# A change to a kernel

A Trainium2 kernel in raw Bass. Each change is traced through the code before it is run; then its result is given, and at the end why.

## The inputs

From the reference program:

~~~python
kernel_name = 'mk_perceiver_d2_seqx_r4_350da2'
~~~

The reference program's inputs, by name, type and shape:

~~~text
x: float32 [16, 64, 256]
ctx_1024: float32 [16, 1601, 256]
L0_xattn_wq: float32 [256, 256]
L0_xattn_bq: float32 [256]
L0_xattn_wk: float32 [256, 256]
L0_xattn_bk: float32 [256]
L0_xattn_wv: float32 [256, 256]
L0_xattn_bv: float32 [256]
L0_xattn_wo: float32 [256, 256]
L0_xattn_bo: float32 [256]
L0_attn_context: float32 [2, 512, 192]
L0_attn_Wq: float32 [256, 1024]
L0_attn_Wk: float32 [192, 1024]
L0_attn_Wv: float32 [192, 1024]
L0_attn_Wout: float32 [1024, 256]
L0_attn_bout: float32 [256]
L0_ffn_gate_w1: float32 [256, 256]
L0_ffn_gate_b1: float32 [256]
L0_ffn_gate_w2: float32 [8, 256]
L0_ffn_gate_b2: float32 [8]
L0_ffn_W1: float32 [1024, 256]
L0_ffn_b1: float32 [1024]
L0_ffn_W2: float32 [256, 1024]
L0_ffn_b2: float32 [256]
L0_ffn_TW1: float32 [8, 1024, 256]
L0_ffn_Tb1: float32 [8, 1024]
L0_ffn_TW2: float32 [8, 256, 1024]
L0_ffn_Tb2: float32 [8, 256]
L1_xattn_Wq: float32 [256, 256]
L1_xattn_bq: float32 [256]
L1_xattn_Wk: float32 [16, 256]
L1_xattn_bk: float32 [16]
L1_xattn_Wv: float32 [16, 256]
L1_xattn_bv: float32 [16]
L1_xattn_Wo: float32 [256, 256]
L1_xattn_bo: float32 [256]
L1_attn_Wq: float32 [256, 256]
L1_attn_bq: float32 [256]
L1_attn_Wk: float32 [256, 256]
L1_attn_bk: float32 [256]
L1_attn_Wv: float32 [256, 256]
L1_attn_bv: float32 [256]
L1_attn_Wo: float32 [256, 256]
L1_attn_bo: float32 [256]
L1_attn_slopes: float32 [16]
L1_ffn_ln1_w: float32 [256]
L1_ffn_ln2_w: float32 [256]
L1_ffn_Wq: float32 [256, 256]
L1_ffn_Wk: float32 [256, 64]
L1_ffn_Wv: float32 [256, 64]
L1_ffn_Wo: float32 [256, 256]
L1_ffn_Wr: float32 [256, 8]
L1_ffn_Wg: float32 [8, 256, 512]
L1_ffn_Wu: float32 [8, 256, 512]
L1_ffn_Wd: float32 [8, 512, 256]
~~~

## The kernel

This version passes the check below. Parts that the changes do not touch are left out, as marked.

~~~python
from contextlib import ExitStack, contextmanager
import numpy as np
import concourse.bass as bass
from concourse import mybir
F32 = mybir.dt.float32
I32 = mybir.dt.int32
ALU = mybir.AluOpType
ACT = mybir.ActivationFunctionType
AX = mybir.AxisListType.X
P = 128
BATCH, SEQ, DIM = 16, 64, 256
TOKENS = BATCH * SEQ
TILES = TOKENS // P
CHUNKS = DIM // P
BANK = 512
HALVES = TOKENS // BANK
HEADS, HEAD_DIM = 16, 16
PAIRS = HEADS // 2
GROUP_PAIRS = 4
GROUPS = 2
GROUP_HEADS = 8
KEYS = 1601
KEY_TILES = -(-KEYS // P)
KEYS_PADDED = KEY_TILES * P
LAST_KEYS = KEYS - (KEY_TILES - 1) * P
LN_EPS = 1e-5
# ... lines 27 to 29 left out
        self.nc, self.dram = nc, dram
        self.counted = []
# ... lines 32 to 35 left out
        numbers, self.counted = sorted(self.counted), []
# ... lines 37 to 42 left out
    def sbuf(self, stack, name, shape, dtype=F32):
        return stack.enter_context(self.nc.sbuf_tensor(name, shape, dtype))
    def banks(self, stack, name, n):
        return stack.enter_context(self.nc.psum_tensor(name, [P, n, BANK], F32))
    def sem(self, stack, name):
        semaphore = stack.enter_context(self.nc.semaphore(name))
        self.counted.append(semaphore.num)
        return semaphore
def norm_block(core, name, src, dst, dst_t, centered, feature_scale=None, loads=(), fills=(), again=None, bulk=None, moments_ready=False,
               tasks=(), copies=(), copies_after=0, pool_program=None, task_loads=0):
    nc = core.nc
    rounds = 1 if again is None else 2
    last_rows = dst if again is None else again
    with ExitStack() as stack:
        stats, moments = core.stats, core.moments
        units = 2
        spread = [core.sbuf(stack, f"{name}_spread{i}", [P, 3, TILES]) for i in range(rounds)]
        rstd = [core.sbuf(stack, f"{name}_rstd{i}", [P, TILES]) for i in range(rounds)]
        turned = core.banks(stack, f"{name}_turned", 4)
        loaded = core.sem(stack, f"{name}_loaded")
        tasks_loaded = core.sem(stack, f"{name}_tasks_loaded")
        sums_done = core.sem(stack, f"{name}_sums_done")
        aggregated = core.sem(stack, f"{name}_aggregated")
        own_step = core.sem(stack, f"{name}_own_step")
        spread_ready = core.sem(stack, f"{name}_spread_ready")
        root_ready = core.sem(stack, f"{name}_root_ready")
        first_rows_ready = core.sem(stack, f"{name}_first_rows_ready")
        rows_ready = core.sem(stack, f"{name}_rows_ready")
        turned_ready = core.sem(stack, f"{name}_turned_ready")
        turned_moved = core.sem(stack, f"{name}_turned_moved")
        products_ready = core.sem(stack, f"{name}_products_ready")
        moved = {on: core.sem(stack, f"{name}_moved_{on}") for on in ("dve", "act")}
        copied = core.sem(stack, f"{name}_copied")
        psum = core.banks(stack, f"{name}_psum", 2 * units) if tasks else None
        def moved_count(on, n):
            return sum(task[2] == on for task in tasks[:n])
        def unit(i):
            return psum[:, 2 * (i % units):2 * (i % units) + 2, :]
        with core.block() as block:
# ... lines 82 to 99 left out
            def _(pool):
                for tile, value in fills:
                    nc.gpsimd.memset(tile, value)
                if pool_program is not None:
                    pool.wait_ge(loaded, 16 * (len(loads) - task_loads))
                    pool_program(pool)
# ... lines 106 to 108 left out
                def step(ins):
                    steps[0] += 1
                    ins.then_inc(own_step, 1)
                    dve.wait_ge(own_step, steps[0])
                def inverse_root(i):
                    dve.wait_ge(root_ready, i + 1)
                    step(nc.vector.reciprocal(spread[i][:, 2], spread[i][:, 1]))
                    step(nc.vector.tensor_tensor(spread[i][:, 2], spread[i][:, 2], spread[i][:, 0], ALU.mult))
                    step(nc.vector.tensor_tensor(spread[i][:, 2], spread[i][:, 2], spread[i][:, 1], ALU.add))
                    step(nc.vector.tensor_scalar(spread[i][:, 2], spread[i][:, 2], 0.5, None, ALU.mult))
                    step(nc.vector.reciprocal(rstd[i][:], spread[i][:, 2]))
# ... lines 120 to 158 left out
            def _(pe):
# ... lines 160 to 170 left out
                for i, (products, _, on) in enumerate(tasks):
# ... lines 172 to 178 left out
                    last.then_inc(products_ready, 1)
            @block.scalar
            def _(act):
                for i in range(rounds):
                    act.wait_ge(spread_ready, i + 1)
                    nc.scalar.activation(spread[i][:, 1], spread[i][:, 0], ACT.Sqrt).then_inc(root_ready, 1)
                for half in range(HALVES):
                    act.wait_ge(turned_ready, half + 1)
                    for c in range(CHUNKS):
                        scale = 1.0 if feature_scale is None else feature_scale[:, c:c + 1]
                        last = nc.scalar.activation(dst_t[:, c, half * BANK:(half + 1) * BANK],
                                                    turned[:, HALVES * c + half, :], ACT.Copy if feature_scale is None else ACT.Identity,
                                                    scale=scale)
                    last.then_inc(turned_moved, 1)
                if tasks:
                    act.wait_ge(tasks_loaded, 16 * task_loads)
                for i, (_, move, on) in enumerate(tasks):
# ... lines 196 to 201 stand in the diff
    with ExitStack() as stack:
        psum = core.banks(stack, f"{name}_psum", 2 * units)
        products_ready = core.sem(stack, f"{name}_products_ready")
        moved = {on: core.sem(stack, f"{name}_moved_{on}") for on in ("dve", "act")}
        own_step = core.sem(stack, f"{name}_own_step")
        copied = core.sem(stack, f"{name}_copied")
        def moved_count(i):
            return sum(tasks[k][2] == tasks[i][2] for k in range(i + 1))
        with core.block() as block:
            @block.sync
            def _(sp):
                for tile, view in copies:
                    sp.dma_start(tile, view).then_inc(copied, 16)
                if copies:
                    sp.wait_ge(copied, 16 * len(copies))
# ... lines 217 to 219 left out
            def _(pe):
                for i, (products, _, on) in enumerate(tasks):
                    if i >= units:
                        pe.wait_ge(moved[tasks[i - units][2]], moved_count(i - units))
                    u = 2 * (i % units)
                    for part, lhs_t, rhs, start, stop, _ in products:
                        last = nc.tensor.matmul(part(psum[:, u:u + 2, :]), lhs_t, rhs, start=start, stop=stop)
                    last.then_inc(products_ready, 1)
# ... lines 228 to 230 left out
                def step(ins):
                    steps[0] += 1
                    ins.then_inc(own_step, 1)
                    dve.wait_ge(own_step, steps[0])
# ... lines 235 to 239 left out
            def _(act):
                for i, (_, move, on) in enumerate(tasks):
                    if on == "act":
                        act.wait_ge(products_ready, i + 1)
                        move(psum[:, 2 * (i % units):2 * (i % units) + 2, :], None).then_inc(moved["act"], 1)
def feature_products(weights, m, src_t, chunks=CHUNKS, rows=P, cols=P):
# ... lines 246 to 250 left out
    tasks = []
    for weights, m_tiles, src_t, dst, bias, relu in jobs:
        for m in range(m_tiles):
            def move_dve(unit, step, m=m, dst=dst, bias=bias, relu=relu):
                out = dst[:, m, :].rearrange("p (h n) -> p h n", h=HALVES)
                if bias is None:
                    return nc.vector.tensor_copy(out, unit)
                if relu:
                    return nc.vector.tensor_scalar(out, unit, bias[:, m:m + 1], 0.0, ALU.add, ALU.max)
                return nc.vector.tensor_scalar(out, unit, bias[:, m:m + 1], None, ALU.add)
            def move_act(unit, step, m=m, dst=dst, bias=bias, relu=relu):
                out = dst[:, m, :].rearrange("p (h n) -> p h n", h=HALVES)
                func = ACT.Relu if relu else (ACT.Copy if bias is None else ACT.Identity)
                return nc.scalar.activation(out, unit, func, bias=0.0 if bias is None else bias[:, m:m + 1])
# ... lines 265 to 267 left out
def add_projection(core, name, heads_t, chunks, weights, x, limit=None):
    nc = core.nc
    tasks = []
    for t in range(TILES):
        products = [(lambda u: u[:, 0, 0:DIM], heads_t[:, k, t * P:(t + 1) * P], weights[:, k, :],
                     k == 0, k == chunks - 1, 0) for k in range(chunks)]
        def move(unit, step, t=t):
            added = nc.vector.tensor_tensor(x[:, t, :], unit[:, 0, 0:DIM], x[:, t, :], ALU.add)
            if limit is None:
                step(added)
                step(nc.vector.bn_stats(core.stats[:, t, :], x[:, t, :]))
                return nc.vector.bn_aggr(core.moments[:, t, :], core.stats[:, t, :])
            step(added)
            return nc.vector.tensor_scalar(x[:, t, :], x[:, t, :], -limit, limit, ALU.max, ALU.min)
# ... lines 282 to 288 left out
PAIR_ROWS = 2 * HEAD_DIM
def cross_attention(core):
    nc, dram, x = core.nc, core.dram, core.x
# ... lines 292 to 294 left out
        def sb(stack, name, shape, dtype=F32):
            return core.sbuf(stack, f"{layer}_{name}", shape, dtype)
        wo, wk, wv = (sb(outer, n, [P, CHUNKS, DIM]) for n in ("wo", "wk", "wv"))
        w_shared, b_shared = sb(outer, "w_shared", [P, CHUNKS, PAIR_ROWS]), sb(outer, "b_shared", [P, 1])
        bk, bv = sb(outer, "bk", [P, GROUPS]), sb(outer, "bv", [P, GROUPS])
        heads_t = sb(outer, "heads_t", [P, GROUPS, TOKENS])
        bo = sb(outer, "bo", [P, DIM])
        cross_attention_block(core, layer, x, wo, wk, wv, bk, bv, bo, w_shared, b_shared, scratch, heads_t)
        add_projection(core, f"{layer}_out", heads_t, CHUNKS, wo, x)
def cross_attention_block(core, layer, x, wo, wk, wv, bk, bv, bo, w_shared, b_shared, scratch, heads_t):
    nc, dram = core.nc, core.dram
    SCALE = float(HEAD_DIM) ** -0.5
    CHUNKS_PER_GROUP = len(K_STARTS)
# ... lines 308 to 316 left out
    with ExitStack() as stack:
        def sb(name, shape, dtype=F32):
            return core.sbuf(stack, f"{layer}_{name}", shape, dtype)
        def sem(name):
            return core.sem(stack, f"{layer}_{name}")
        def sem_of_both(name):
            both.append(stack.enter_context(nc.semaphore(f"{layer}_{name}")))
# ... lines 324 to 517 left out
                def _(pool):
                    for i in range(2):
                        nc.gpsimd.memset(q_stack[i][:].bitcast(F32), 0.0).then_inc(zeros_ready, 1)
                    for i in range(2):
                        nc.gpsimd.memset(v_shared[i][:, KEY_TILES - 1, :], 0.0).then_inc(zeros_ready, 1)
                    split_parts(pool, 0)
# ... lines 524 to 558 left out
                    def step(ins):
                        steps[0] += 1
                        ins.then_inc(own_step, 1)
                        dve.wait_ge(own_step, steps[0])
# ... lines 563 to 626 left out
        turned = core.banks(stack, f"{layer}_turned", 2)
# ... lines 628 to 643 left out
        turned_ready = sem("turned_ready")
        turned_moved = sem("turned_moved")
# ... lines 646 to 870 left out
    nc, dram, x = core.nc, core.dram, core.x
    with ExitStack() as outer:
        heads_t = core.sbuf(outer, "wide_heads_t", [P, WIDE_HEADS, TOKENS])
# ... lines 874 to 884 left out
                    (tile[h][:], dram[f"L0_attn_{n}"][h]) for h in range(2) for tile, n in ((w_q, "wq"), (w_k, "wk"), (w_v, "wv"))])
# ... lines 886 to 888 left out
    nc, dram, x = core.nc, core.dram, core.x
# ... lines 890 to 894 left out
        def sb(name, shape):
            return core.sbuf(stack, f"wide_{name}", shape)
        def sem(name):
            return core.sem(stack, f"wide_{name}")
        q_t = [sb(f"q_t{i}", [P, TOKENS]) for i in range(2)]
        k_t = [sb(f"k_t{i}", [P, WIDE_KEYS]) for i in range(2)]
# ... lines 901 to 903 left out
        stats = [sb(f"stats{i}", [P, 4]) for i in range(2)]
        scores = [core.banks(stack, f"wide_scores{i}", 2) for i in range(2)]
        turned = core.banks(stack, "wide_turned", 2)
# ... lines 907 to 918 left out
        turned_ready = sem("turned_ready")
        turned_moved = sem("turned_moved")
# ... lines 921 to 938 left out
            def _(pool):
                pool.wait_ge(out_loaded, 32)
                nc.gpsimd.tensor_tensor(x[:], x[:], bout[:].unsqueeze(1).to_broadcast([P, TILES, DIM]), ALU.add)
# ... lines 942 to 970 left out
                def turn(h, t):
                    n = TILES * h + t
                    pe.wait_ge(probs_ready, n + 1)
                    if not (isinstance(h, int) and n == 0):
                        pe.wait_ge(turned_moved, n)
                    for i in range(WIDE_KEY_TILES):
                        last = nc.tensor.transpose(turned[:, i // 4, (i % 4) * P:(i % 4 + 1) * P],
                                                   probs[t % 2][:, i * P:(i + 1) * P], core.ident[:])
                    last.then_inc(turned_ready, 1)
# ... lines 980 to 1088 left out
    nc, dram, x = core.nc, core.dram, core.x
    with ExitStack() as outer:
        def sb(stack, name, shape):
            return core.sbuf(stack, f"ffn_{name}", shape)
        xn_t, gate_t = (sb(outer, n, [P, CHUNKS, TOKENS]) for n in ("xn_t", "gate_t"))
# ... lines 1094 to 1098 left out
            xn = sb(inner, "xn", [P, TILES, DIM])
# ... lines 1100 to 1106 left out
def merged_ffn_block(core, xn_t, gate_t, gate_tiles):
    nc, dram, x = core.nc, core.dram, core.x
    with ExitStack() as stack:
        def sb(name, shape):
            return core.sbuf(stack, f"ffn_{name}", shape)
        def sem(name):
            return core.sem(stack, f"ffn_{name}")
# ... lines 1114 to 1122 left out
        spread = sb("spread", [P, BATCH, SPREAD])
# ... lines 1124 to 1136 left out
        spread_ready = sem("spread_ready")
# ... lines 1138 to 1151 left out
        with core.block() as block:
# ... lines 1153 to 1299 left out
            def _(act):
                act.wait_ge(bias_1_ready, 1)
                for m in range(HIDDEN_TILES):
                    for half in range(HALVES):
                        act.wait_ge(up_done, HALVES * m + half + 1)
                        for i in range(BATCH // HALVES):
                            b = half * (BATCH // HALVES) + i
                            last = nc.scalar.activation(hidden_t[:, m, b * SEQ:(b + 1) * SEQ],
                                                        up_psum[:, half, i * SEQ:(i + 1) * SEQ], ACT.Gelu_apprx_tanh,
                                                        bias=bias_1[:, m, b:b + 1])
                        last.then_inc(hidden_ready, 1)
SPLIT_ROWS = 4 * HEAD_DIM
SHARED_BUFFERS = 3
CHUNKS_OF_KEYS = len(K_STARTS)
def shared_attention(core):
    nc, dram, x = core.nc, core.dram, core.x
    scratch = nc.dram_tensor("q_scratch", [2, CHUNKS, P, TOKENS], F32, kind="Internal").ap()
# ... lines 1317 to 1323 stand in the diff
        k = [sb(outer, f"k{i}", [P, EVEN_KEYS], F32R) for i in range(SHARED_BUFFERS)]
        q = [sb(outer, f"q{i}", [P, HEADS, SEQ], F32R) for i in range(SHARED_BUFFERS)]
        wq, bq = sb(outer, "wq", [P, CHUNKS, DIM]), sb(outer, "bq", [P, CHUNKS])
        norm_block(core, "shared_norm", x, core.hn, core.hn_t, True, moments_ready=True,
                   fills=[(t[SPLIT_ROWS:].bitcast(F32), 0.0) for t in (*k, *q)],
                   loads=[(t[:], dram[f"L1_xattn_{n}"]) for t, n in ((wq, "wq"), (wo, "wo"), (bq, "bq"), (bv, "bv"))]
# ... lines 1330 to 1336 stand in the diff
    RING_UNITS = 2 * PAIRS
    COLUMN_TILES = 4
    TILE_COLS = HEADS * SEQ // COLUMN_TILES
    BUFFERS = SHARED_BUFFERS
# ... lines 1341 to 1345 left out
    with ExitStack() as stack:
        def sb(name, shape, dtype=F32):
            return core.sbuf(stack, f"shared_{name}", shape, dtype)
        def sem(name):
            return core.sem(stack, f"shared_{name}")
# ... lines 1351 to 1356 left out
        rows = sb("rows", [P, 2, COLUMN_TILES, HEAD_DIM])
# ... lines 1358 to 1360 left out
        parts = [core.h[:].rearrange("p t n -> p (t n)").rearrange("p (c n) -> p c n", c=CHUNKS).bitcast(F32R),
                 heads_t[:].bitcast(F32R)]
# ... lines 1363 to 1374 left out
        loaded = [sem(f"loaded{i}") for i in range(BUFFERS)]
# ... lines 1376 to 1387 left out
        rows_ready = sem("rows_ready")
# ... lines 1389 to 1397 left out
        with core.block() as block:
# ... lines 1399 to 1614 left out
            def _(act):
# ... lines 1616 to 1620 left out
                def batch(b):
                    for t in range(KEY_TILES):
# ... lines 1623 to 1626 left out
                        for h in range(2):
                            act.wait_ge(scored, 2 * n + h + 1)
                            nc.scalar.activation(exps[n % 2][0:m, h * BANK:(h + 1) * BANK], scores[0:m, h, :],
                                                 ACT.Exp, scale=SCALE).then_inc(exps_done, 1)
                        if t == MAXIMA_STEP and b + 1 < BATCH:
                            move_maxima(b + 1)
                for i, (m, half) in enumerate(query_units):
                    act.wait_ge(queries_ready, i + 1)
                    nc.scalar.activation(parts[0][:, m, half * BANK:(half + 1) * BANK], ring[:, i, :], ACT.Identity,
                                         bias=bq[:, m:m + 1]).then_inc(high_ready, 1)
                act.wait_ge(v1_loaded, 16)
                nc.scalar.activation(v[:, :, 0:KEY_TILES - 1, 0:HEAD_DIM], v1[:, :, 0:KEY_TILES - 1, :], ACT.Copy)
                nc.scalar.activation(v[0:LAST_KEYS, :, KEY_TILES - 1, 0:HEAD_DIM], v1[0:LAST_KEYS, :, KEY_TILES - 1, :],
                                     ACT.Copy).then_inc(values_placed, 1)
                move_maxima(0)
                for b in range(BATCH):
                    batch(b)
def value_tasks(nc, xn_t, wv, v):
    tasks = []
# ... lines 1646 to 1663 stand in the diff
    VALUE_COLS = HEAD_DIM + 1
    TURNED_HEADS = 256
    with ExitStack() as stack:
        def sb(n, shape):
            return core.sbuf(stack, f"{name}_{n}", shape)
        def sem(n):
            return core.sem(stack, f"{name}_{n}")
# ... lines 1671 to 1677 left out
        turned = core.banks(stack, f"{name}_turned", 2)
# ... lines 1679 to 1686 left out
        turned_ready = sem("turned_ready")
        turned_moved = sem("turned_moved")
        weighed_ready = sem("weighed_ready")
        inverse_ready = sem("inverse_ready")
# ... lines 1691 to 1704 stand in the diff
                    nc.gpsimd.tensor_tensor(core.x[:], core.x[:], out_bias[:].unsqueeze(1).to_broadcast([P, TILES, DIM]), ALU.add)
# ... lines 1706 to 1711 stand in the diff
                        for i in range(2):
                            b = 2 * u + i
                            last = nc.tensor.matmul(scores[u % 2][i * SEQ:(i + 1) * SEQ, g, :].rearrange("p (j k) -> p j k", k=SEQ),
                                                    q_t[:, g, b * SEQ:(b + 1) * SEQ],
                                                    core.k_blocks[:, g, :, b * SEQ:(b + 1) * SEQ], start=True, stop=True,
                                                    skip_group_check=True)
                    last.then_inc(scored, 1)
                def turn(u):
                    for half in range(2):
                        pe.wait_ge(exp_done, 2 * u + half + 1)
                        if u > 0:
                            pe.wait_ge(turned_moved, 2 * (u - 1) + half + 1)
# ... lines 1724 to 1726 left out
                        last.then_inc(turned_ready, 1)
# ... lines 1728 to 1801 left out
            def _(act):
                def exp(u):
# ... lines 1804 to 1811 left out
                    nc.scalar.activation(probs[u % 2][:, GROUP_HEADS:], logits[u % 2][:, GROUP_HEADS:], ACT.Exp,
                                         scale=-1.0).then_inc(exp_done, 1)
                def move_turned(u):
                    for half in range(2):
                        act.wait_ge(turned_ready, 2 * u + half + 1)
                        if u > 0:
                            act.wait_ge(weighed_ready, u)
                        nc.scalar.activation(probs_t[:, half * HALF_PAIRS:(half + 1) * HALF_PAIRS, :].rearrange("p n q -> p (n q)"),
                                             turned[:, half, :], ACT.Copy).then_inc(turned_moved, 1)
                exp(0)
                for u in range(UNITS):
                    if u + 1 < UNITS:
                        exp(u + 1)
                    move_turned(u)
def alibi_attention(core):
    nc, dram, x = core.nc, core.dram, core.x
# ... lines 1828 to 1853 stand in the diff
LIMIT = 100.0
def rotary_tasks(core, name, stack, xn_t, weights, swapped, cos, sin, dst):
# ... lines 1856 to 1875 stand in the diff
    nc, dram, x, h, hn, hn_t = core.nc, core.dram, core.x, core.h, core.hn, core.hn_t
    with ExitStack() as inner:
        def sb(stack, name, shape):
            return core.sbuf(stack, f"moe_{name}", shape)
        wq, wq_swapped, wk, wk_swapped, wv = (
            sb(inner, n, [P, CHUNKS, DIM]) for n in ("wq", "wq_swapped", "wk", "wk_swapped", "wv"))
        cos, sin = sb(inner, "cos", [P, SEQ]), sb(inner, "sin", [P, SEQ])
        causal = sb(inner, "causal", [P, HEADS, SEQ])
# ... lines 1884 to 1901 stand in the diff
        w_in = core.sbuf(stack, "experts_w_in", [P, EXPERTS, 2, CHUNKS, EXPERT_HIDDEN])
        w_out = core.sbuf(stack, "experts_w_out", [P, EXPERTS, EXPERT_TILES, DIM])
        by_slot = core.sbuf(stack, "moe_by_slot", [P, 2, SLOT_TILES])
        sources, targets = (core.sbuf(stack, f"moe_{n}", [P, SLOT_TILES], I32) for n in ("sources", "targets"))
        tile_expert = core.sbuf(stack, "moe_tile_expert", [P, SLOT_TILES], I32)
        weights_loaded = stack.enter_context(nc.semaphore("experts_weights_loaded"))
        choice_block(core, w_in, w_out, weights_loaded, by_slot, sources, targets, tile_expert)
        experts_block(core, w_in, w_out, weights_loaded, by_slot[:, 1, :], sources, targets, tile_expert, out)
def choice_block(core, w_in, w_out, weights_loaded, by_slot, sources, targets, tile_expert):
    nc, dram, h, hn, hn_t, wo, router = core.nc, core.dram, core.h, core.hn, core.hn_t, core.wo, core.router
    heads_t = hn[:].rearrange("p t n -> p (t n)").rearrange("p (c n) -> p c n", c=CHUNKS)
# ... lines 1913 to 1917 left out
        def sb(name, s):
            return core.sbuf(stack, f"router_{name}", s)
        def sem(name):
            return core.sem(stack, f"router_{name}")
        stats, moments = core.stats, core.moments
        spread, rstd = sb("spread", [P, 3, TILES]), sb("rstd", [P, TILES])
# ... lines 1924 to 1937 left out
        turned = [core.banks(stack, f"router_turned{i}", 1) for i in range(2)]
# ... lines 1939 to 1941 left out
        filled = slot_psum[:, 0, 0:2 * SLOT_TILES]
# ... lines 1943 to 1952 left out
        turned_ready = sem("turned_ready")
        turned_moved = sem("turned_moved")
        logits_ready = sem("logits_ready")
        sums_done = sem("sums_done")
        moments_ready = sem("moments_ready")
        spread_ready = sem("spread_ready")
        root_ready = sem("root_ready")
        rstd_ready = sem("rstd_ready")
        rows_ready = sem("rows_ready")
# ... lines 1962 to 1968 left out
        own_step = sem("own_step")
        with core.block() as block:
            @block.sync
            def _(sp):
                sp.dma_start(ranks[:], dram["ranks"]).then_inc(ranks_loaded, 16)
                for e in range(EXPERTS):
                    if e == FIRST_EXPERTS:
                        sp.wait_ge(rows_ready, TILES)
                    sp.dma_start(w_in[:, e], dram["expert_in"][e]).then_inc(weights_loaded, 16)
                    sp.dma_start(w_out[:, e], dram["expert_out"][e]).then_inc(weights_loaded, 16)
# ... lines 1979 to 1987 left out
                def turn(t):
                    pe.wait_ge(h_ready, t + 1)
                    if t >= 2:
                        pe.wait_ge(turned_moved, t - 1)
                    for c in range(CHUNKS):
                        last = nc.tensor.transpose(turned[t % 2][:, 0, c * P:(c + 1) * P], h[:, t, c * P:(c + 1) * P], core.ident[:])
                    last.then_inc(turned_ready, 1)
# ... lines 1995 to 2038 left out
                def step(ins):
                    steps[0] += 1
                    ins.then_inc(own_step, 1)
                    dve.wait_ge(own_step, steps[0])
# ... lines 2043 to 2141 left out
def experts_block(core, w_in, w_out, weights_loaded, shares, sources, targets, tile_expert, out):
    nc, x, h = core.nc, core.x, core.h
    IN_BUFFERS, OUT_BUFFERS = 4, 3
    LAST_UNITS = TILES // 2
    with ExitStack() as stack:
        def sb(name, shape):
            return core.sbuf(stack, f"experts_{name}", shape)
        def sem(name):
            return core.sem(stack, f"experts_{name}")
        rows = [sb(f"rows{i}", [P, DIM]) for i in range(IN_BUFFERS)]
# ... lines 2152 to 2327 left out
def perceiver(nc, dram, out):
    core = Core(nc, dram)
    with ExitStack() as stack:
        core.x = core.sbuf(stack, "x", [P, TILES, DIM])
        core.ident = core.sbuf(stack, "ident", [P, P])
        core.even_head = core.sbuf(stack, "even_head", [P, 1])
        core.stats, core.moments = core.sbuf(stack, "stats", [P, TILES, 6]), core.sbuf(stack, "moments", [P, TILES, 2])
        core.odd_head = core.sbuf(stack, "odd_head", [P, 1])
        core.v1_scratch = nc.dram_tensor("v1_scratch", [BATCH, P, KEY_TILES * HEAD_DIM], F32, kind="Internal").ap()
        core.k1_scratch = nc.dram_tensor("k1_scratch", [BATCH, 2, HEAD_DIM, len(K_STARTS), BANK], F32, kind="Internal").ap()
# ... lines 2338 to 2340 left out
        core.h = core.sbuf(stack, "moe_h", [P, TILES, DIM])
        core.hn, core.hn_t = core.sbuf(stack, "moe_hn", [P, TILES, DIM]), core.sbuf(stack, "moe_hn_t", [P, CHUNKS, TOKENS])
        core.ln1 = core.sbuf(stack, "moe_ln1", [P, CHUNKS])
        core.ln2, core.router = core.sbuf(stack, "moe_ln2", [P, CHUNKS]), core.sbuf(stack, "moe_router", [P, CHUNKS, EXPERTS])
        core.order = core.sbuf(stack, "moe_order", [P, EXPERTS])
        core.wo = core.sbuf(stack, "moe_wo", [P, CHUNKS, DIM])
        core.rows = nc.dram_tensor("moe_rows", [TOKENS, DIM], F32, kind="Internal").ap()
# ... lines 2348 to 2353 stand in the diff
        moe_experts(core, out)
def chunked(w, rows=P):
    k = w.shape[0]
    return w.reshape(k // rows, rows, w.shape[1]).transpose(1, 0, 2)
def column(b):
# ... lines 2359 to 2444 left out
def kernel(**inputs):
# ... lines 2446 to 2449 left out
    dram = {k[3:]: nc.dram_tensor(k, v.shape, mybir.dt.from_np(v.dtype), kind="ExternalInput").ap()
# ... lines 2451 to 2456 left out
~~~

## The check

Each version is built for the chip and then run in the instruction-level simulator with its race detector on. The run must end, and the outputs must be finite and agree with the reference within bounds. A version can fail by a data race, a semaphore race, a deadlock, NaN or inf, wrong values, a read of memory that it has not written, or a refusal by the build. The simulator fills memory that was never written with NaN and refuses most reads of bytes that still belong to an earlier tile.

## Change 1, to the kernel above

~~~diff
--- before.py
+++ after.py
@@ -196,6 +196,185 @@
                     if on == "act":
                         act.wait_ge(products_ready, i + 1)
                         move(unit(i), None).then_inc(moved["act"], 1)
+def joint_block(core, name, heads_t, chunks, weights, dst, dst_t, feature_scale=None, again=None, loads=(), task_loads=0, fills=(),
+                tasks=(), unit_banks=1, turn_after=2, copies=(), keys_copied=None, copies_after=(), pool_program=None):
+    nc, x = core.nc, core.x
+    stats, moments = core.stats, core.moments
+    rounds = 1 if again is None else 2
+    last_rows = dst if again is None else again
+    per_half = TILES // HALVES
+    slots = 4 // unit_banks
+    with ExitStack() as stack:
+        spread = [[core.sbuf(stack, f"{name}_spread{i}{h}", [P, 3, per_half]) for h in range(HALVES)] for i in range(rounds)]
+        rstd = [[core.sbuf(stack, f"{name}_rstd{i}{h}", [P, per_half]) for h in range(HALVES)] for i in range(rounds)]
+        psum = core.banks(stack, f"{name}_psum", 4)
+        turned = core.banks(stack, f"{name}_turned", 4)
+        loaded = core.sem(stack, f"{name}_loaded")
+        tasks_loaded = core.sem(stack, f"{name}_tasks_loaded")
+        row_done = core.sem(stack, f"{name}_row_done")
+        row_added = core.sem(stack, f"{name}_row_added")
+        own_step = core.sem(stack, f"{name}_own_step")
+        spread_ready = [core.sem(stack, f"{name}_spread_ready{i}") for i in range(rounds)]
+        root_ready = [core.sem(stack, f"{name}_root_ready{i}") for i in range(rounds)]
+        rows_ready = core.sem(stack, f"{name}_rows_ready")
+        turned_ready = core.sem(stack, f"{name}_turned_ready")
+        turned_moved = core.sem(stack, f"{name}_turned_moved")
+        products_ready = core.sem(stack, f"{name}_products_ready")
+        moved = {on: core.sem(stack, f"{name}_moved_{on}") for on in ("dve", "act")}
+        def moved_count(on, n):
+            return sum(task[2] == on for task in tasks[:n])
+        def unit(i):
+            return psum[:, unit_banks * (i % slots):unit_banks * (i % slots + 1), :]
+        with core.block() as block:
+            @block.sync
+            def _(sp):
+                for i, (tile, view) in enumerate(loads):
+                    sp.dma_start(tile, view).then_inc(tasks_loaded if i < task_loads else loaded, 16)
+                for half_copies, n in zip(copies, copies_after):
+                    for on in ("dve", "act"):
+                        if moved_count(on, n):
+                            sp.wait_ge(moved[on], moved_count(on, n))
+                    for tile, view in half_copies:
+                        sp.dma_start(tile, view).then_inc(keys_copied, 16)
+                sp.wait_ge(tasks_loaded, 16 * task_loads)
+                if len(loads) > task_loads:
+                    sp.wait_ge(loaded, 16 * (len(loads) - task_loads))
+            @block.gpsimd
+            def _(pool):
+                for tile, value in fills:
+                    nc.gpsimd.memset(tile, value)
+                if pool_program is not None:
+                    pool.wait_ge(loaded, 16 * (len(loads) - task_loads))
+                    pool_program(pool)
+            @block.tensor
+            def _(pe):
+                def turn(half):
+                    for t in range(half * per_half, (half + 1) * per_half):
+                        pe.wait_ge(rows_ready, t + 1)
+                        for c in range(CHUNKS):
+                            last = nc.tensor.transpose(turned[:, HALVES * c + half, (t % per_half) * P:(t % per_half + 1) * P],
+                                                       last_rows[:, t, c * P:(c + 1) * P], core.ident[:])
+                    last.then_inc(turned_ready, 1)
+                def run_task(i):
+                    products, _, _, half = tasks[i]
+                    if i < slots:
+                        pe.wait_ge(row_added, per_half + unit_banks * (i + 1))
+                    else:
+                        on = tasks[i - slots][2]
+                        pe.wait_ge(moved[on], moved_count(on, i - slots + 1))
+                    pe.wait_ge(turned_moved, half + 1)
+                    for part, lhs_t, rhs, start, stop in products:
+                        last = nc.tensor.matmul(part(unit(i)), lhs_t, rhs, start=start, stop=stop)
+                    last.then_inc(products_ready, 1)
+                for t in range(TILES):
+                    if t >= 4:
+                        pe.wait_ge(row_added, t - 3)
+                    for k in range(chunks):
+                        last = nc.tensor.matmul(psum[:, t % 4, 0:DIM], heads_t[:, k, t * P:(t + 1) * P], weights[:, k, :],
+                                                start=k == 0, stop=k == chunks - 1)
+                    last.then_inc(row_done, 1)
+                turn(0)
+                pe.wait_ge(tasks_loaded, 16 * task_loads)
+                for i in range(turn_after):
+                    run_task(i)
+                turn(1)
+                for i in range(turn_after, len(tasks)):
+                    run_task(i)
+            @block.vector
+            def _(dve):
+                steps = [0]
+                def step(ins):
+                    steps[0] += 1
+                    ins.then_inc(own_step, 1)
+                    dve.wait_ge(own_step, steps[0])
+                def inverse_root(i, half):
+                    tile = spread[i][half]
+                    dve.sem_inc(spread_ready[i], 1)
+                    dve.wait_ge(root_ready[i], half + 1)
+                    step(nc.vector.reciprocal(tile[:, 2], tile[:, 1]))
+                    step(nc.vector.tensor_tensor(tile[:, 2], tile[:, 2], tile[:, 0], ALU.mult))
+                    step(nc.vector.tensor_tensor(tile[:, 2], tile[:, 2], tile[:, 1], ALU.add))
+                    step(nc.vector.tensor_scalar(tile[:, 2], tile[:, 2], 0.5, None, ALU.mult))
+                    step(nc.vector.reciprocal(rstd[i][half][:], tile[:, 2]))
+                for half in range(HALVES):
+                    rows = range(half * per_half, (half + 1) * per_half)
+                    variance = moments[:, half * per_half:(half + 1) * per_half, 1]
+                    for t in rows:
+                        dve.wait_ge(row_done, t + 1)
+                        nc.vector.tensor_tensor(x[:, t, :], psum[:, t % 4, 0:DIM], x[:, t, :], ALU.add).then_inc(row_added, 1)
+                        dve.wait_ge(row_added, t + 1)
+                        step(nc.vector.bn_stats(stats[:, t, :], x[:, t, :]))
+                        nc.vector.bn_aggr(moments[:, t, :], stats[:, t, :]).then_inc(own_step, 1)
+                        steps[0] += 1
+                    dve.wait_ge(own_step, steps[0])
+                    step(nc.vector.tensor_scalar(spread[0][half][:, 0], variance, LN_EPS, None, ALU.add))
+                    inverse_root(0, half)
+                    for t in rows:
+                        ins = nc.vector.tensor_scalar(dst[:, t, :], x[:, t, :], moments[:, t, 0:1],
+                                                      rstd[0][half][:, t % per_half:t % per_half + 1], ALU.subtract, ALU.mult)
+                        if again is None:
+                            ins.then_inc(rows_ready, 1)
+                        else:
+                            ins.then_inc(own_step, 1)
+                            steps[0] += 1
+                    if again is not None:
+                        step(nc.vector.tensor_tensor(spread[1][half][:, 0], variance, rstd[0][half][:], ALU.mult))
+                        step(nc.vector.tensor_tensor(spread[1][half][:, 0], spread[1][half][:, 0], rstd[0][half][:], ALU.mult))
+                        step(nc.vector.tensor_scalar(spread[1][half][:, 0], spread[1][half][:, 0], LN_EPS, None, ALU.add))
+                        inverse_root(1, half)
+                        for t in rows:
+                            nc.vector.tensor_scalar(again[:, t, :], dst[:, t, :], rstd[1][half][:, t % per_half:t % per_half + 1],
+                                                    None, ALU.mult).then_inc(rows_ready, 1)
+                dve.wait_ge(tasks_loaded, 16 * task_loads)
+                for i, (_, move, on, _) in enumerate(tasks):
+                    if on == "dve":
+                        dve.wait_ge(products_ready, i + 1)
+                        move(unit(i), step).then_inc(moved["dve"], 1)
+            @block.scalar
+            def _(act):
+                def root(i, half):
+                    act.wait_ge(spread_ready[i], half + 1)
+                    nc.scalar.activation(spread[i][half][:, 1], spread[i][half][:, 0], ACT.Sqrt).then_inc(root_ready[i], 1)
+                def move_turned(half):
+                    act.wait_ge(turned_ready, half + 1)
+                    for c in range(CHUNKS):
+                        scale = 1.0 if feature_scale is None else feature_scale[:, c:c + 1]
+                        last = nc.scalar.activation(dst_t[:, c, half * BANK:(half + 1) * BANK], turned[:, HALVES * c + half, :],
+                                                    ACT.Copy if feature_scale is None else ACT.Identity, scale=scale)
+                    last.then_inc(turned_moved, 1)
+                def run_moves(first, end):
+                    for i in range(first, end):
+                        _, move, on, _ = tasks[i]
+                        if on == "act":
+                            act.wait_ge(products_ready, i + 1)
+                            move(unit(i), None).then_inc(moved["act"], 1)
+                for i in range(rounds):
+                    root(i, 0)
+                move_turned(0)
+                for i in range(rounds):
+                    root(i, 1)
+                act.wait_ge(tasks_loaded, 16 * task_loads)
+                run_moves(0, turn_after)
+                move_turned(1)
+                run_moves(turn_after, len(tasks))
+def half_products(weights, m, src_t, half, chunks=CHUNKS):
+    return [(lambda u: u[:, 0, :], weights[:, k, m * P:(m + 1) * P], src_t[:, k, half * BANK:(half + 1) * BANK],
+             k == 0, k == chunks - 1) for k in range(chunks)]
+def half_tasks(core, weights, src_t, dst, bias, relu, half, engines):
+    nc = core.nc
+    tasks = []
+    for m in range(CHUNKS):
+        def move_dve(unit, step, m=m):
+            out = dst[:, m, half * BANK:(half + 1) * BANK]
+            if relu:
+                return nc.vector.tensor_scalar(out, unit[:, 0, :], bias[:, m:m + 1], 0.0, ALU.add, ALU.max)
+            return nc.vector.tensor_scalar(out, unit[:, 0, :], bias[:, m:m + 1], None, ALU.add)
+        def move_act(unit, step, m=m):
+            return nc.scalar.activation(dst[:, m, half * BANK:(half + 1) * BANK], unit[:, 0, :], ACT.Relu if relu else ACT.Identity,
+                                        bias=bias[:, m:m + 1])
+        on = engines[m % len(engines)]
+        tasks.append((half_products(weights, m, src_t, half), move_dve if on == "dve" else move_act, on, half))
+    return tasks
 def dense_block(core, name, tasks, copies=(), pool_program=None):
     nc = core.nc
     units = 4
@@ -1317,7 +1496,7 @@
     with ExitStack() as outer:
         def sb(stack, name, shape, dtype=F32):
             return core.sbuf(stack, f"shared_{name}", shape, dtype)
-        wo, heads_t = sb(outer, "wo", [P, CHUNKS, DIM]), sb(outer, "heads_t", [P, CHUNKS, TOKENS])
+        wo, heads_t = core.shared_wo, core.heads_t
         bv, bo = sb(outer, "bv", [P, 1]), sb(outer, "bo", [P, DIM])
         v = sb(outer, "v", [P, BATCH, KEY_TILES, 2 * HEAD_DIM])
         v1 = sb(outer, "v1", [P, BATCH, KEY_TILES, HEAD_DIM])
@@ -1330,7 +1509,6 @@
                    + [(bo[:], dram["L1_xattn_bo"].partition_broadcast(P)), (core.ln1[:], dram["L1_ffn_ln1"]),
                       (core.ln2[:], dram["L1_ffn_ln2"])])
         shared_attention_block(core, k, q, wq, bq, v, v1, bv, bo, scratch, heads_t)
-        add_projection(core, "shared_out", heads_t, CHUNKS, wo, x)
 def shared_attention_block(core, k, q, wq, bq, v, v1, bv, bo, scratch, heads_t):
     nc = core.nc
     SCALE = float(HEAD_DIM) ** -0.5
@@ -1646,18 +1824,20 @@
     per_unit = 4
     for b0 in range(0, BATCH, per_unit):
         products = [(lambda u, i=i, e=e: u[e * SEQ:(e + 1) * SEQ, 0, i * P:(i + 1) * P],
-                     xn_t[:, k, (b0 + i) * SEQ:(b0 + i + 1) * SEQ], wv[:, k, e * P:(e + 1) * P], k == 0, k == CHUNKS - 1, b0 * HALVES // BATCH)
+                     xn_t[:, k, (b0 + i) * SEQ:(b0 + i + 1) * SEQ], wv[:, k, e * P:(e + 1) * P], k == 0, k == CHUNKS - 1)
                     for i in range(per_unit) for k in range(CHUNKS) for e in range(2)]
         def move(unit, step, b0=b0):
             return nc.scalar.activation(v[:, b0:b0 + per_unit, :, 0:HEAD_DIM].rearrange("p b n d -> p (b n) d"),
                                         unit[:, 0, :].rearrange("p (n d) -> p n d", d=HEAD_DIM), ACT.Copy)
-        tasks.append((products, move, "act"))
+        tasks.append((products, move, "act", b0 * HALVES // BATCH))
     return tasks
 def key_block_copies(core, k_t):
-    return [(core.k_blocks[j * HEAD_DIM:(j + 1) * HEAD_DIM, :, j, :], k_t[j * HEAD_DIM:(j + 1) * HEAD_DIM, :, :])
-            for j in range(GROUP_HEADS)]
-def self_attention_block(core, name, q_t, v, bias, bv, heads_t, fills=(), out_bias=None):
+    return [[(core.k_blocks[j * HEAD_DIM:(j + 1) * HEAD_DIM, :, j, half * BANK:(half + 1) * BANK],
+              k_t[j * HEAD_DIM:(j + 1) * HEAD_DIM, :, half * BANK:(half + 1) * BANK]) for j in range(GROUP_HEADS)]
+            for half in range(HALVES)]
+def self_attention_block(core, name, q_t, v, bias, bv, heads_t, keys_copied, out_bias=None):
     nc = core.nc
+    core.counted.append(keys_copied.num)
     SCALE = float(HEAD_DIM) ** -0.5
     UNITS = BATCH // 2
     HALF_PAIRS = PAIRS // 2
@@ -1691,14 +1871,10 @@
         mixed_ready = sem("mixed_ready")
         heads_turned_ready = sem("heads_turned_ready")
         heads_ready = sem("heads_ready")
-        filled = sem("filled")
         with core.block() as block:
             @block.sync
             def _(sp):
-                for tile, view in fills:
-                    sp.dma_start(tile, view).then_inc(filled, 16)
-                if fills:
-                    sp.wait_ge(filled, 16 * len(fills))
+                sp.wait_ge(keys_copied, 16 * GROUP_HEADS * HALVES)
             @block.gpsimd
             def _(pool):
                 if out_bias is not None:
@@ -1706,6 +1882,7 @@
             @block.tensor
             def _(pe):
                 def score(u):
+                    pe.wait_ge(keys_copied, 16 * GROUP_HEADS * (u * HALVES // UNITS + 1))
                     if u >= 2:
                         pe.wait_ge(logits_ready, u - 1)
                     for g in range(GROUPS):
@@ -1828,26 +2005,33 @@
     with ExitStack() as stack:
         def sb(name, shape):
             return core.sbuf(stack, f"alibi_{name}", shape)
-        wq, wk, wv, wo = (sb(n, [P, CHUNKS, DIM]) for n in ("wq", "wk", "wv", "wo"))
+        wq, wk, wv = (sb(n, [P, CHUNKS, DIM]) for n in ("wq", "wk", "wv"))
+        wo, heads_t = core.alibi_wo, core.heads_t
         bq, bk, bv = (sb(n, [P, CHUNKS]) for n in ("bq", "bk", "bv"))
         bo = sb("bo", [P, DIM])
         distance, slopes = sb("distance", [P, SEQ]), sb("slopes", [P, HEADS])
         bias = sb("bias", [P, HEADS, SEQ])
         xn, xn_t = sb("xn", [P, TILES, DIM]), sb("xn_t", [P, CHUNKS, TOKENS])
         q_t, k_t = sb("q_t", [P, CHUNKS, TOKENS]), sb("k_t", [P, CHUNKS, TOKENS])
-        v, heads_t = sb("v", [P, BATCH, PAIRS, HEAD_DIM + 1]), sb("heads_t", [P, CHUNKS, TOKENS])
+        v = sb("v", [P, BATCH, PAIRS, HEAD_DIM + 1])
+        keys_copied = stack.enter_context(nc.semaphore("alibi_keys_copied"))
         def make_bias(pool):
             nc.gpsimd.tensor_tensor(bias[:], distance[:].unsqueeze(1).to_broadcast([P, HEADS, SEQ]),
                                     slopes[:].unsqueeze(2).to_broadcast([P, HEADS, SEQ]), ALU.mult)
-        norm_block(core, "alibi_norm", x, xn, xn_t, True, fills=[(v[:, :, :, HEAD_DIM:HEAD_DIM + 1], 1.0)],
-                   loads=[(t[:], dram[f"L1_attn_{n}"]) for t, n in ((wk, "wk"), (bk, "bk"), (wq, "wq"), (bq, "bq"), (wv, "wv"),
-                                                                    (wo, "wo"), (bv, "bv"))]
-                   + [(distance[:], dram["distance"]), (slopes[:], dram["L1_attn_slopes"].partition_broadcast(P)),
-                      (bo[:], dram["L1_attn_bo"].partition_broadcast(P))],
-                   moments_ready=True, tasks=feature_tasks(core, [(wk, CHUNKS, xn_t, k_t, bk, False), (wq, CHUNKS, xn_t, q_t, bq, False)])
-                   + value_tasks(nc, xn_t, wv, v), task_loads=5, copies=key_block_copies(core, k_t), copies_after=CHUNKS, pool_program=make_bias)
-        self_attention_block(core, "alibi", q_t, v, bias, bv, heads_t, [], bo)
-        add_projection(core, "alibi_out", heads_t, CHUNKS, wo, x)
+        tasks = []
+        for half in range(HALVES):
+            tasks += half_tasks(core, wk, xn_t, k_t, bk, False, half, ("act",))
+            tasks += half_tasks(core, wq, xn_t, q_t, bq, False, half, ("act",) if half == 0 else ("dve",))
+            tasks += [task for task in value_tasks(nc, xn_t, wv, v) if task[3] == half]
+        per_half = len(tasks) // HALVES
+        joint_block(core, "alibi_joint", heads_t, CHUNKS, core.shared_wo, xn, xn_t, fills=[(v[:, :, :, HEAD_DIM:HEAD_DIM + 1], 1.0)],
+                    loads=[(t[:], dram[f"L1_attn_{n}"]) for t, n in ((wk, "wk"), (bk, "bk"), (wq, "wq"), (bq, "bq"), (wv, "wv"),
+                                                                     (wo, "wo"), (bv, "bv"))]
+                    + [(distance[:], dram["distance"]), (slopes[:], dram["L1_attn_slopes"].partition_broadcast(P)),
+                       (bo[:], dram["L1_attn_bo"].partition_broadcast(P))],
+                    task_loads=5, tasks=tasks, turn_after=4, copies=key_block_copies(core, k_t), keys_copied=keys_copied,
+                    copies_after=(CHUNKS, per_half + CHUNKS), pool_program=make_bias)
+        self_attention_block(core, "alibi", q_t, v, bias, bv, heads_t, keys_copied, bo)
 EXPERTS = 8
 EXPERT_HIDDEN = 512
 EXPERT_TILES = EXPERT_HIDDEN // P
@@ -1856,20 +2040,20 @@
     nc = core.nc
     parts = [[core.sbuf(stack, f"{name}_part_{n}{i}", [P, BANK // SEQ, SEQ]) for n in ("cos", "sin")] for i in range(2)]
     tasks = []
-    for m in range(CHUNKS):
-        for h in range(HALVES):
+    for h in range(HALVES):
+        for m in range(CHUNKS):
             products = [(lambda u, i=i: u[:, i, :], w[:, k, m * P:(m + 1) * P], xn_t[:, k, h * BANK:(h + 1) * BANK],
-                         k == 0, k == CHUNKS - 1, h) for i, w in enumerate((weights, swapped)) for k in range(CHUNKS)]
+                         k == 0, k == CHUNKS - 1) for i, w in enumerate((weights, swapped)) for k in range(CHUNKS)]
             def move(unit, step, m=m, h=h):
                 views = [unit[:, i, :].rearrange("p (b s) -> p b s", s=SEQ) for i in range(2)]
                 shape = [P, BANK // SEQ, SEQ]
-                part_cos, part_sin = parts[h % 2]
+                part_cos, part_sin = parts[m % 2]
                 nc.vector.tensor_tensor(part_cos[:], views[0], cos[:].unsqueeze(1).to_broadcast(shape), ALU.mult)
                 step(nc.vector.tensor_tensor(part_sin[:], views[1], sin[:].unsqueeze(1).to_broadcast(shape), ALU.mult))
                 last = nc.vector.tensor_tensor(dst[:, m, h * BANK:(h + 1) * BANK].rearrange("p (b s) -> p b s", s=SEQ),
                                                part_cos[:], part_sin[:], ALU.add)
                 return last
-            tasks.append((products, move, "dve"))
+            tasks.append((products, move, "dve", h))
     return tasks
 SLOT_TILES = TOKENS * 2 // P + EXPERTS - 1
 def moe_attention(core):
@@ -1884,18 +2068,21 @@
         q_t, k_t = sb(inner, "q_t", [P, CHUNKS, TOKENS]), sb(inner, "k_t", [P, CHUNKS, TOKENS])
         v = sb(inner, "v", [P, BATCH, PAIRS, HEAD_DIM + 1])
         heads_t = hn[:].rearrange("p t n -> p (t n)").rearrange("p (c n) -> p c n", c=CHUNKS)
-        norm_block(core, "moe_norm", x, h, hn_t, True, core.ln1, again=hn, fills=[(v[:, :, :, HEAD_DIM:HEAD_DIM + 1], 1.0)],
-                   loads=[(t[:], dram[f"L1_ffn_{n}"]) for t, n in (
-                       (wk, "wk"), (wk_swapped, "wk_swapped"))]
-                   + [(cos[:], dram["cos"]), (sin[:], dram["sin"])]
-                   + [(t[:], dram[f"L1_ffn_{n}"]) for t, n in (
-                       (wq, "wq"), (wq_swapped, "wq_swapped"), (wv, "wv"), (core.wo, "wo"), (core.router, "router"))]
-                   + [(causal[:], dram["causal"]), (core.order[:], dram["order"])],
-                   moments_ready=True, task_loads=7,
-                   tasks=rotary_tasks(core, "moe_k", inner, hn_t, wk, wk_swapped, cos, sin, k_t)
-                   + rotary_tasks(core, "moe_q", inner, hn_t, wq, wq_swapped, cos, sin, q_t) + value_tasks(nc, hn_t, wv, v),
-                   copies=key_block_copies(core, k_t), copies_after=CHUNKS * HALVES)
-        self_attention_block(core, "moe_attn", q_t, v, causal, None, heads_t)
+        keys_copied = inner.enter_context(nc.semaphore("moe_keys_copied"))
+        products = (rotary_tasks(core, "moe_k", inner, hn_t, wk, wk_swapped, cos, sin, k_t)
+                    + rotary_tasks(core, "moe_q", inner, hn_t, wq, wq_swapped, cos, sin, q_t) + value_tasks(nc, hn_t, wv, v))
+        tasks = [task for half in range(HALVES) for task in products if task[3] == half]
+        per_half = len(tasks) // HALVES
+        joint_block(core, "moe_joint", core.heads_t, CHUNKS, core.alibi_wo, h, hn_t, core.ln1, again=hn,
+                    fills=[(v[:, :, :, HEAD_DIM:HEAD_DIM + 1], 1.0)],
+                    loads=[(t[:], dram[f"L1_ffn_{n}"]) for t, n in ((wk, "wk"), (wk_swapped, "wk_swapped"))]
+                    + [(cos[:], dram["cos"]), (sin[:], dram["sin"])]
+                    + [(t[:], dram[f"L1_ffn_{n}"]) for t, n in (
+                        (wq, "wq"), (wq_swapped, "wq_swapped"), (wv, "wv"), (core.wo, "wo"), (core.router, "router"))]
+                    + [(causal[:], dram["causal"]), (core.order[:], dram["order"])],
+                    task_loads=7, tasks=tasks, unit_banks=2, turn_after=2, copies=key_block_copies(core, k_t), keys_copied=keys_copied,
+                    copies_after=(CHUNKS, per_half + CHUNKS))
+        self_attention_block(core, "moe_attn", q_t, v, causal, None, heads_t, keys_copied)
 def moe_experts(core, out):
     nc, dram = core.nc, core.dram
     with ExitStack() as stack:
@@ -2348,6 +2535,8 @@
         core.found = nc.dram_tensor("moe_found", [1 + 2 * TOKENS, DIM], F32, kind="Internal").ap()
         with ExitStack() as late:
             core.k_blocks = core.sbuf(late, "k_blocks", [P, GROUPS, GROUP_HEADS, TOKENS])
+            core.heads_t = core.sbuf(late, "heads_t", [P, CHUNKS, TOKENS])
+            core.shared_wo, core.alibi_wo = (core.sbuf(late, f"{n}_wo", [P, CHUNKS, DIM]) for n in ("shared", "alibi"))
             shared_attention(core)
             alibi_attention(core)
             moe_attention(core)
~~~

### Trace

1. Hunks in order.
- New `joint_block`: projection rows, residual add, layer norm, transposes and product tasks in one block. It takes 4 + 4 PSUM banks, new semaphores, and `spread`/`rstd` per half.
- New `half_products`/`half_tasks`: 5-field products, 4-field tasks, one half each.
- `shared_attention`: `wo` and `heads_t` come from `core`; `add_projection` is removed.
- `value_tasks`: 5-field products, half as a fourth task field.
- `key_block_copies`: two lists of 8 DMAs.
- `self_attention_block`: takes `keys_copied`, appends it to `counted`, adds an SP wait and PE waits, drops `filled`.
- `alibi_attention` and `moe_attention`: use `joint_block`.
- `rotary_tasks`: order becomes half, then m; `parts[m % 2]`.
- `perceiver`: `core.heads_t`, `shared_wo`, `alibi_wo`.

2. Projection rows. PE writes bank `t % 4`. Row 4 waits `row_added` >= 1 and row 7 waits >= 4. DVE adds row t after `row_done` >= t+1, then waits `row_added` >= t+1 before `bn_stats`. Row 4 overwrites bank 0 only after row 0 was added. `bn_aggr` raises `own_step` without an immediate wait, but `steps[0]` counts it, so the next `step` and the wait before `spread` cover it.

3. Can the first tasks take banks still holding rows? Alibi has 4 slots: tasks 0..3 wait `row_added` >= 5, 6, 7, 8, and bank i last held row 4+i. MoE has 2 slots: tasks 0 and 1 wait >= 6 and 8; unit 0 held rows 4 and 5, unit 1 rows 6 and 7. Later tasks wait for the move of task i-slots: alibi task 4 needs `moved["act"]` >= 1, task 8 needs 5; MoE task 2 needs `moved["dve"]` >= 1. All counts match.

4. Deadlock across the halves. ACT runs `root(i, 0)`, `move_turned(0)`, `root(i, 1)`, moves below `turn_after`, `move_turned(1)`, then the rest. PE finishes all rows with only `row_added` >= 4, which DVE reaches in half 0. `turn(0)` needs `rows_ready` >= 4, which needs the half 0 roots. DVE half 1 needs `root(0, 1)`, which follows `turned_ready` >= 1. PE tasks 0..3 then need `row_added` up to 8, raised before DVE asks for the second root. In MoE, tasks 0 and 1 are DVE moves; PE goes on to `turn(1)` without their moves, and DVE reaches them after its rows. No cycle.

5. Root handshake. `dve.sem_inc(spread_ready[i], 1)` is a sequencer increment, which alone proves no completion of engine work. Both callers put `step(...)` in front, whose wait on `own_step` closes that. There is one semaphore per round, with waits at 1 and 2, incremented by DVE alone. Use of `dve.sem_inc` elsewhere lies in omitted lines.

6. Transposes. Half 0 uses `turned` banks 0 and 2, half 1 banks 1 and 3. ACT copies one pair while PE writes the other. Tasks wait `turned_moved` >= half+1, so `xn_t`/`hn_t` columns exist before use. In MoE, `hn` is written per row with `rows_ready`; `dst` rows are covered by `own_step` first.

7. Rotary temporaries. Order is k m0, k m1, q m0, q m1 within a half; k and q own separate `parts`. Before k m0 of half 1 rewrites parts 0, several DVE `step` waits have passed since its last reader. The unwaited cosine product is counted by the in-order sine step.

8. Loads. Alibi's first five are wk, bk, wq, bq, wv; MoE's first seven are wk, wk_swapped, cos, sin, wq, wq_swapped, wv. PE, DVE and ACT wait on the full total 80 or 112. Alibi's `wo` load writes `core.alibi_wo` while PE reads `core.shared_wo`, which is separate. MoE later reads `alibi_wo`, loaded two blocks earlier with SP's full `loaded` wait.

9. Tuple shapes. `run_task` unpacks five product fields; rotary, value and half products now give five. `norm_block` and `dense_block` tasks keep their own form where printed.

10. Space. PSUM is exactly 8 banks. SBUF grows 2 KiB during shared and alibi phases (the other `wo`), and in MoE by heads_t 8 KiB plus two wo, 4 KiB: 12 KiB. Omitted allocations prevent a total.

11. Copies on SP. Alibi: tasks are K, K, Q, Q, V, V per half, six each. `copies_after=(2, 8)` gives `moved["act"]` >= 2, then >= 8: half 0 has six act moves and half 1 two K moves. MoE: first `moved["dve"]` >= 2, then dve >= 6 and act >= 2. So each half's `k_t` is complete before its DMA reads it.

12. Who waits for the copies? Eight half 0 DMAs raise `keys_copied` to 128 and eight half 1 DMAs to 256. SP issues half 1 with no wait on `keys_copied`, and leaves the block waiting only for `tasks_loaded` and `loaded`. Thus all 16 may be in flight entering `self_attention_block`. There SP waits 256, but PE does not wait for SP: `pe.wait_ge(keys_copied, 16 * GROUP_HEADS * (u * HALVES // UNITS + 1))`.

13. Values: u = 0..3 give 128, u = 4..7 give 256. The 256 wait is the total and is sound. The 128 wait is meant to say half 0 has landed. Can other increments meet it? With seven half 0 DMAs done and one half 1 DMA done, the count is also 128. The Trainium skill's DMA page says completion is not FIFO per issuing engine and that two DMAs in flight sharing a semaphore can pass a partial wait early. The waits on `moved` between the issue groups order K moves, not the earlier DMAs' completion. A block boundary, on the printed waits, does not await them either.

14. Consequence: `score(0)` reads all eight head slots of `core.k_blocks[:, g, :, 0:64]`, possibly while a half 0 DMA still writes one. It is both a semaphore ambiguity and an unordered access behind it. Printed neighbours avoid such partial waits: `tasks_loaded` stands apart from `loaded`, and the shared block has `loaded{i}` per buffer. The old code waited on the whole `copied` count.

15. Clearing. `keys_copied` enters `counted` only in the second block, where SP awaits 256. The clear's position is in omitted lines; `weights_loaded` also spans blocks uncounted.

16. Ranking. Arithmetic, banks and engine order close. The wait at 128 in alibi's self attention is met first, and the same wait recurs in MoE. Real timing probably lets half 0 land much earlier, so values would be right, but a detector of ambiguous waits should object. The forecast is a semaphore race; the remaining doubt is whether same-queue DMAs are treated as ordered.

Verdict before the run: it fails with a semaphore race (chance of passing: 30 in 100).

### Result

The version failed with a semaphore race.

~~~text
SemaphoreRace: PE (I-20849) waits for semaphore $121 alibi_keys_copied >= 128, which can be met by SP (I-20521) (incremented it to 16), SP (I-20522) (incremented it to 32), SP (I-20523) (incremented it to 48), SP (I-20524) (incremented it to 64), SP (I-20525) (incremented it to 80), SP (I-20526) (incremented it to 96), SP (I-20527) (incremented it to 112), SP (I-20528) (incremented it to 128) and also by SP (I-20530) (incremented it to 144), SP (I-20531) (incremented it to 160), SP (I-20532) (incremented it to 176), SP (I-20533) (incremented it to 192), SP (I-20534) (incremented it to 208), SP (I-20535) (incremented it to 224), SP (I-20536) (incremented it to 240), SP (I-20537) (incremented it to 256): on hardware the wait may pass after either.
~~~

## Trying a fix

Steps 12 and 13 found this fault. PE (I-20849) is `score`'s wait on `alibi_keys_copied` for 128; SP I-20521 to I-20528 are the half 0 copies, and I-20530 to I-20537 the unordered half 1 copies. Waiting in `joint_block` between the groups mends MoE too.

~~~diff
--- before.py
+++ after.py
@@ -231,5 +231,7 @@
                 for i, (tile, view) in enumerate(loads):
                     sp.dma_start(tile, view).then_inc(tasks_loaded if i < task_loads else loaded, 16)
-                for half_copies, n in zip(copies, copies_after):
+                for half, (half_copies, n) in enumerate(zip(copies, copies_after)):
+                    if half > 0:
+                        sp.wait_ge(keys_copied, 16 * half * len(half_copies))
                     for on in ("dve", "act"):
                         if moved_count(on, n):
~~~

SP now sees all eight half 0 increments at 128 before it issues any half 1 copy, so every later increment follows those that PE's wait counts. The wait for 256 remains a total. Half 0 copies depend only on earlier K moves, so no cycle arises, and no semaphore or memory is added. The remaining risk is a hidden second fault, chiefly how the left-out clearing handles `keys_copied`, or something later in MoE. Chance of passing: 84 in 100.

The patched version passed the check.

The run confirms that the doubled source of the count was the fault, and both attention blocks pass; the patched version was not run on a chip. The patch cures the race but adds more order than needed: half 1's copies no longer overlap half 0's, since SP holds them back until all eight have landed. The forecast's worry about clearing rests on left-out lines.

## Why change 1 failed

A partial wait on DMA increments is sound only if each increment it did not count is ordered after it, or after those it did. The Trainium skill's DMA page gives the ground: completion is not FIFO per issuing engine. Before the change, the copies formed one group, likely awaited whole. On a chip PE could read `core.k_blocks` before a half 0 copy lands; the page reports stale data from such sharing.

The trace in hindsight. The forecast was right, by the real cause. Step 13 decided it. Step 14 is too narrow in one range: "`core.k_blocks[:, g, :, 0:64]`" for `score(0)`; b takes 0 and 1, so columns 0:128 are read.

The result settles step 16's doubt for this wait: the checker does not treat the increments of these same-queue DMAs as ordered. Step 13's block boundary, step 14's claim about the old `copied` wait where it concerns `norm_block`, and step 15's clear rest on left-out lines. The unordered `k_blocks` read in step 14 is the same fault's consequence; in the patched version the wait for 128 orders it.

To carry over. When a change splits a DMA batch into groups and lets a consumer wait for the first group, check that every increment the wait does not count is ordered after the wait, or after all the increments it counts; issue order on one queue does not give that order.
